# A change to a kernel

A Trainium2 kernel in raw Bass. Each change is traced through the code before it is run; then its result is given, and at the end why.

## The inputs

From the reference program:

~~~python
kernel_name = 'mk_early_fusion_d1_tok_img768_r4_a693d9'
~~~

The reference program's inputs, by name, type and shape:

~~~text
x: float32 [64, 12, 224, 224]
txt: float32 [64, 32, 192]
L0_tok_channel_weights: float32 [12, 192]
L0_attn_norm_scale: float32 [192]
L0_attn_norm_bias: float32 [192]
L0_attn_W_attn: float32 [192, 576]
L0_attn_b_attn: float32 [576]
L0_attn_W_proj: float32 [192, 192]
L0_attn_b_proj: float32 [192]
L0_attn_sinks: float32 [12]
L0_attn_rezero: float32 [1]
L0_ffn_gate_w: float32 [8, 192]
L0_ffn_w13: float32 [8, 1024, 192]
L0_ffn_w2: float32 [8, 192, 512]
L0_ffn_norm_w: float32 [8, 192]
~~~

## The kernel

This version passes the check below. Parts that the changes do not touch are left out, as marked.

~~~python
import math
from contextlib import ExitStack
import numpy as np
import concourse.bass as bass
from concourse import mybir
IMG, PATCH, CH = 224, 16, 12
SIDE = IMG // PATCH
HALF = PATCH // 2
GRP = 4
NG = CH // GRP
XP = GRP * SIDE * 2
XF = HALF * IMG
D = 192
HEADS, HD = 12, 16
PAIRS = HEADS // 2
TXT = 32
T = SIDE * SIDE + TXT
TT = T // 2
IMG1 = SIDE * SIDE - TT
C = D // 2
C1 = C + 1
E, TOPK, HID = 8, 2, 512
NEG = -1e30
FAR = 1 << 20
RW = 204
COL_W, COL_ID = D, D + E
LN_EPS, RMS_EPS = 1e-5, 1e-6
SUB = 4
ROWS = TT * SUB
def capacity(tokens):
    return int(math.ceil(1.25 * TOPK * tokens / E))
# ... lines 32 to 58 left out
    filler = np.zeros((TT, 2, 2, RW), np.uint32)
    for par in range(2):
# ... lines 61 to 77 left out
CONST_NAMES = ["cos", "sin", "ident", "mask_q0", "mask_q1", "mask_k", "sel", "split", "small",
               "before", "patch", "filler"]
class Batch:
    def __init__(self, half, par, lag=0):
        self.par = (par - lag) % 2
        self.half = half + (par - lag) // 2
        self.b = 2 * half + (par - lag)
    def ago(self, n):
        return Batch(self.half, self.par, n)
def wait(eng, sem, value):
    if not (isinstance(value, int) and value <= 0):
        eng.wait_ge(sem, value)
def hold(eng, sem, value, held):
    if not (isinstance(value, int) and value <= 0):
        eng.wait_ge(sem, value)
        eng.sem_inc(held, 1)
def build(nc, x, txt, chan_w, norm_scale, norm_bias, w_attn, b_attn, w_proj, b_proj, sinks,
          rezero, gate_t, w13_t, w2_t, norm_w_t, const, out):
    fp32, fp32r, bf16 = mybir.dt.float32, mybir.dt.float32r, mybir.dt.bfloat16
    u32 = mybir.dt.uint32
    ALU, ACT, AX = mybir.AluOpType, mybir.ActivationFunctionType, mybir.AxisListType
    B = x.shape[0]
    TOKENS = B * T
    CAP = capacity(TOKENS)
    SLOTS = E * CAP
    FILLS = CAP // T
    TILES = CAP // ROWS
    assert FILLS * T == CAP and TILES * ROWS == CAP and TILES % 2 == 0 and B % 2 == 0
    assert CAP % (2 * T) == 0
    moe_rows = nc.dram_tensor("moe_rows", [SLOTS + ROWS, RW], fp32).ap()
    ctx = ExitStack()
    with ctx:
        def sb(name, shape, dt=fp32):
            return ctx.enter_context(nc.sbuf_tensor(name, shape, dt))
        def sem(name):
            return ctx.enter_context(nc.semaphore(name))
        bank = [ctx.enter_context(nc.psum_tensor(f"bank{i}", [128, 512], fp32)) for i in range(8)]
# ... lines 115 to 125 left out
        before = sb("before", [TT, TT], bf16)
        ones = sb("ones", [TT, TT], bf16)
        patch = sb("patch", [XP, SIDE])
        filler = sb("filler", [TT, 2, 2, RW], u32)
# ... lines 130 to 197 left out
        taken = 0
        def view(parts, a, b):
            nonlocal taken
            taken += a * b
            assert taken <= 2 * NG * XF
            return arena[0:parts, taken - a * b:taken].rearrange("p (a b) -> p a b", a=a)
        w_raw = view(128, 2, 2 * HID)
        xr = [view(TT, SUB, RW) for _ in range(2)]
        z = view(TT, SUB, 256)
        act_g = view(128, 2, ROWS)
        hid = view(128, 4, ROWS)
        y = view(TT, SUB, D)
        ys = [view(TT, SUB, D) for _ in range(2)]
        nw = sb("nw", [128, 2])
        w_hi = [sb(f"w_hi{i}", [128, 2, 2 * HID], fp32r) for i in range(2)]
        w_lo = [sb(f"w_lo{i}", [128, 2, 2 * HID], fp32r) for i in range(2)]
        w_dn = [prob[:, 4 * D * i:4 * D * (i + 1)].rearrange("p (j n) -> p j n", j=4) for i in range(2)]
        sq = prob[0:TT, 8 * D:(8 + SUB) * D].rearrange("p (s n) -> p s n", s=SUB)
        ssum = sb("ssum", [TT, SUB])
        rms = sb("rms", [TT, SUB])
        rms2 = sb("rms2", [TT, SUB])
        za_hi = sb("za_hi", [128, ROWS], fp32r)
        za_lo = sb("za_lo", [128, ROWS], fp32r)
        zb_hi = sb("zb_hi", [128, ROWS], fp32r)
        zb = sb("zb", [128, ROWS], fp32r)
        w_slot = sb("w_slot", [TT, SUB])
        who = [sb(f"who{i}", [TT, SUB], u32) for i in range(2)]
        loaded = sem("loaded")
        staged = sem("staged")
        unstaged = sem("unstaged")
        cleared = sem("cleared")
        prepared = sem("prepared")
# ... lines 230 to 232 left out
        held = sem("held")
# ... lines 234 to 239 left out
        spare_set = sem("spare_set")
# ... lines 241 to 276 left out
        w_loaded = sem("w_loaded")
        w_rounded = sem("w_rounded")
        w_split = sem("w_split")
        rows_loaded = [sem(f"rows_loaded{i}") for i in range(2)]
        squared, rms_sum, rms_made, z_scaled, z_made = (sem(n) for n in ("squared", "rms_sum", "rms_made", "z_scaled", "z_made"))
        za_turned, zb_turned = sem("za_turned"), sem("zb_turned")
        za_rounded, zb_rounded = sem("za_rounded"), sem("zb_rounded")
        za_split, zb_split = sem("za_split"), sem("zb_split")
        gate_up = [sem(f"gate_up{j}") for j in range(4)]
        silued = sem("silued")
        hid_made = [sem(f"hid_made{j}") for j in range(4)]
        down = sem("down")
        y_added, y_weighted = sem("y_added"), sem("y_weighted")
        added = [sem(f"added{i}") for i in range(2)]
        N_SMALL = 21
        MASKS = 5
        def setup_sync(sp):
            for dst, src in (
                (cos[:, :, :], const["cos"]), (sin[:, :, :], const["sin"]), (ident[:, :], const["ident"]),
# ... lines 296 to 304 left out
            ):
                with nc.allow_non_contiguous_dma(reason="columns of a few vectors"):
                    sp.dma_start(dst, src).then_inc(loaded, 16)
            for g in range(NG):
                sp.dma_start(chan[:, g, :], chan_w[GRP * g:GRP * (g + 1), :].unsqueeze(1)
                             .to_broadcast([GRP, SIDE * 2, D])).then_inc(loaded, 16)
            sp.wait_ge(cleared, 1)
            sp.dma_start(w_out[0:C, :, :], w_proj.rearrange("(c p) n -> p c n", p=C)).then_inc(loaded, 16)
# ... lines 313 to 316 left out
            for n, (name, parts, width) in enumerate((("mask_q0", TT, 4 * TT), ("mask_q1", TT, 2 * T),
# ... lines 318 to 321 left out
                if len(src.shape) == 3:
                    src = src.rearrange("p a b -> p (a b)")
                sp.dma_start(staging[0:parts, 0:width], src).then_inc(staged, 16)
            sp.wait_ge(loaded, 16 * N_SMALL)
            sp.dma_start(out[TOKENS:TOKENS + ROWS, :].rearrange("(p s) n -> p s n", s=SUB),
                         filler[:, 0, 0, 0:D].bitcast(fp32).unsqueeze(1).to_broadcast([TT, SUB, D])
                         ).then_inc(spare_set, 16)
            sp.dma_start(moe_rows[SLOTS:SLOTS + ROWS, :].rearrange("(a p s) n -> p a (s n)", p=TT, s=2),
                         filler[:, 0:ROWS // T, :, :].bitcast(fp32).rearrange("p a s n -> p a (s n)")
                         ).then_inc(spare_set, 16)
            sp.wait_ge(folded, 1)
            sp.dma_start(w_qkv[C:C1, 1, :], b_fold[:, :]).then_inc(bias_placed, 16)
        x_img = x.rearrange("b (g c) (q r) w -> b (c q) g (r w)", g=NG, r=HALF)
        out_b = out[0:TOKENS, :].rearrange("(b t p) n -> b p t n", t=2, p=TT)
        rows_e = moe_rows[0:SLOTS, :].rearrange("(e f p s) n -> f p e (s n)", e=E, p=TT, s=2)
        def load_image(sp, at):
            wait(sp, x_pooled, NG * (at.b - 1))
            sp.dma_start(xin[at.par][:, :, :], x_img[at.b, :, :, :]).then_inc(x_loaded[at.par], 16)
        def load_text(sp, at):
            wait(sp, ln1_done, at.b - 1)
            wait(sp, h_kept, at.b - 1)
            sp.dma_start(h[at.par][IMG1:TT, 1, :], txt[at.b, :, :]).then_inc(txt_loaded[at.par], 16)
        def fill_slots(sp, at):
            wait(sp, filled[at.par], 16 * at.half)
            sp.dma_start(rows_e[at.b, :, :, :],
                         filler[:, at.par, :, :].bitcast(fp32).rearrange("p s n -> p (s n)")
                         .unsqueeze(1).to_broadcast([TT, E, 2 * RW])).then_inc(filled[at.par], 16)
        def store_h2(sp, at):
            sp.wait_ge(h2_made, at.b + 1)
            sp.dma_start(out_b[at.b, :, :, :], h2[at.par][:, :, :]).then_inc(h2_stored[at.par], 16)
        def setup_vector(dve):
            n = 0
            def done(ins):
                nonlocal n
                n += 1
                ins.then_inc(step0, 1)
            nc.vector.memset(sink_key[:, :], 0.0)
            nc.vector.memset(minus_half[:, :], -0.5)
            nc.vector.memset(w_out[:, :, :], 0.0).then_inc(cleared, 1)
            for tile in (w_qkv[C:C1, :, :], k_t[:, :, :, :].bitcast(fp32), q_t[:, :, :].bitcast(fp32),
                         shift[:, :, :], seen[:, :], val[0][:, :, :, :], val[1][:, :, :, :], row[0][:, :, :],
                         row[1][:, :, :]):
                nc.vector.memset(tile, 0.0)
            done(nc.vector.memset(ones[:, :], 1.0))
            dve.wait_ge(step0, n)
            for tile in (xn[:, :, :, C:C1], yn[:, :, :, C:C1], shift[:, :, 2 * HEADS:2 * HEADS + 2],
                         val[0][:, :, :, HD:HD + 1], val[1][:, :, :, HD:HD + 1]):
                nc.vector.memset(tile, 1.0)
            dve.wait_ge(loaded, 16 * N_SMALL)
            for k, (dst, parts, width) in enumerate((
                    (mask_q0[:, :, :], TT, 4 * TT), (mask_q1[:, :, :], TT, 2 * T), (mask_k[:, :, :], TT, 4 * TT),
                    (sel[:, :, :], 128, HEADS * (TT + 1)), (before[:, :], TT, TT))):
                dve.wait_ge(staged, 16 * (k + 1))
                src = staging[0:parts, 0:width]
                if len(dst.shape) == 3:
                    src = src.rearrange("p (a b) -> p a b", a=dst.shape[1])
                nc.vector.tensor_copy(dst, src).then_inc(unstaged, 1)
            nc.vector.tensor_copy(ident_r[:, :], ident[:, :])
            nc.vector.tensor_scalar(sink_tok[:, :], sink_tok[:, :], 4.0, None, ALU.mult)
            done(nc.vector.tensor_scalar(sink_ones[:, :], sink_key[:, :], 4.0, None, ALU.mult))
            nc.vector.tensor_copy(token[:, :], small[0:TT, 2 * E:2 * E + 2])
            dve.wait_ge(step0, n)
            done(nc.vector.tensor_copy(sink_hi[:, :], sink_ones[:, :]))
            dve.wait_ge(step0, n)
            done(nc.vector.scalar_tensor_tensor(out=sink_ones[:, :], in0=sink_hi[:, :].bitcast(fp32), scalar=split[:, 3:4],
                                                in1=sink_ones[:, :], op0=ALU.mult, op1=ALU.add))
            dve.wait_ge(step0, n)
            dve.wait_ge(unstaged, 4)
            sink_col = staging[:, 0:HEADS]
            dve.wait_ge(unstaged, 5)
            done(nc.vector.tensor_copy(sink_col, sel[:, :, TT:TT + 1].bitcast(fp32).rearrange("p a b -> p (a b)")))
            dve.wait_ge(step0, n)
            sink_at = sel[:, :, TT:TT + 1].rearrange("p a b -> p (a b)")
            done(nc.vector.tensor_tensor(sink_at, sink_ones[:, :], sink_col, ALU.add))
            dve.wait_ge(fold_done, 1)
            nc.vector.tensor_tensor(b_fold[:, 0:288], bank[0][0:1, 0:288], b_row[:, 0:288], ALU.add)
            nc.vector.tensor_tensor(b_fold[:, 288:576], bank[1][0:1, 0:288], b_row[:, 288:576],
                                    ALU.add).then_inc(folded, 1)
            for c in range(2):
                nc.vector.tensor_scalar(w_qkv[0:C, c, :], w_qkv[0:C, c, :], scale_col[:, c:c + 1], None, ALU.mult)
            nc.vector.tensor_scalar(w_out[:, :, :], w_out[:, :, :], rez[:, 0:1], None,
                                    ALU.mult).then_inc(prepared, 1)
            dve.wait_ge(prepared, 1)
            dve.wait_ge(step0, n)
        def setup_tensor(pe):
            pe.wait_ge(loaded, 16 * N_SMALL)
            for half in range(2):
                for c in range(2):
                    last = nc.tensor.matmul(bank[half][0:1, 0:288], bias_col[:, c:c + 1],
                                            w_qkv[0:C, c, 288 * half:288 * (half + 1)],
                                            start=(c == 0), stop=(c == 1))
            last.then_inc(fold_done, 1)
            pe.wait_ge(prepared, 1)
            pe.wait_ge(bias_placed, 16)
        TURNS = (0, 3, 1, 4, 2, 5)
        def pool_image(dve, at, g):
            if g == 0:
                dve.wait_ge(x_loaded[at.par], 16 * (at.half + 1))
                wait(dve, x_spread, at.b - 1)
            ins = nc.vector.tensor_reduce(
                pooled[at.par][:, g, :], xin[at.par][:, g, :].rearrange("p (r j c) -> p j r c", r=HALF, c=PATCH),
                AX.XY, ALU.add)
            ins.then_inc(x_pooled, 1)
        def norm1_stats(dve, at):
# ... lines 426 to 436 left out
            nc.vector.tensor_scalar(var1[:, :], mv1[:, :, 1:2].rearrange("p a b -> p (a b)"), LN_EPS, None,
                                    ALU.add).then_inc(ln1_step, 1)
        def norm1_apply(dve, at):
            n = at.b + 1
            dve.wait_ge(ln1_step, 4 * n)
            wait(dve, xn_turned, n - 1)
            for t in range(2):
                ins = nc.vector.tensor_scalar(xn[:, t, :, 0:C], h[at.par][:, t, :].rearrange("p (c k) -> p c k", c=2),
                                              mv1[:, t, 0:1], rstd1[:, t:t + 1], ALU.subtract, ALU.mult)
            ins.then_inc(ln1_done, 1)
        def rotate(dve, at, t):
            n = at.b + 1
            dve.wait_ge(qk_made[t], n)
            wait(dve, qk_rotated[t], 2 * at.b)
            src = bank[6 + t][0:TT, 0:2 * D]
            nc.vector.tensor_tensor(rot_c[:, t, :].rearrange("p (a k) -> p a k", k=8), src.rearrange("p (a k) -> p a k", k=8),
                                    cos[:, t, :].unsqueeze(1).to_broadcast([TT, 48, 8]), ALU.mult)
            nc.vector.tensor_tensor(rot_s[:, t, :].rearrange("p (a k) -> p a k", k=16), src.rearrange("p (a k) -> p a k", k=16),
                                    sin[:, t, :].unsqueeze(1).to_broadcast([TT, 24, 16]), ALU.mult).then_inc(qk_read[t], 1)
        def split_qk(dve, at, r):
            dve.wait_ge(qk_rounded, 6 * at.b + r + 1)
# ... lines 458 to 475 left out
        def max_scores(dve, at, k):
# ... lines 477 to 482 left out
            else:
                kk = k - 3
                dst, src = top[:, 1, 2 * kk:2 * kk + 2], bank[(k + 2) % 4][0:TT, 0:2 * T].rearrange("p (a n) -> p a n", a=2)
            nc.vector.tensor_reduce(dst, src, AX.X, ALU.max).then_inc(maxed[k], 1)
        def make_shift(dve, at):
            n = at.b + 1
# ... lines 489 to 496 left out
        def split_shift(dve, at):
            dve.wait_ge(shift_rounded, at.b + 1)
            nc.vector.scalar_tensor_tensor(out=shift_t[:, :], in0=shift_hi[:, :].bitcast(fp32), scalar=split[:, 2:3],
                                           in1=bank[5][:, 0:T], op0=ALU.mult, op1=ALU.add).then_inc(shift_ready, 1)
        def normalize(dve, at, t):
            n = at.b + 1
            dve.wait_ge(y_turned[t], n)
            src = bank[4 + t][0:TT, 0:3 * 128].rearrange("p (a k) -> p a k", k=32)
            nc.vector.reciprocal(rden[:, t, :], src[:, :, HD:HD + 1].rearrange("p a b -> p (a b)")).then_inc(den_ready, 1)
            dve.wait_ge(den_ready, 2 * at.b + t + 1)
            if t == 0:
# ... lines 508 to 512 left out
        def residual(dve, at):
            n = at.b + 1
            dve.wait_ge(projected, n)
            dve.wait_ge(h_kept, n)
            wait(dve, h2_stored[at.par], 16 * at.half)
            nc.vector.tensor_tensor(h2[at.par][:, :, :], bank[5][0:TT, 0:2 * D].rearrange("p (t n) -> p t n", t=2),
                                    h_keep[:, :, :], ALU.add).then_inc(h2_made, 1)
        def norm2_stats(dve, at):
            n = at.b + 1
# ... lines 522 to 530 left out
            nc.vector.tensor_scalar(var2[:, :], mv2[:, :, 1:2].rearrange("p a b -> p (a b)"), LN_EPS, None,
                                    ALU.add).then_inc(ln2_step, 1)
        def norm2_apply(dve, at):
            n = at.b + 1
            dve.wait_ge(ln2_step, 4 * n)
            wait(dve, scattered[at.par], 64 * at.half)
            for t in range(2):
                ins = nc.vector.tensor_scalar(row[at.par][:, t, 0:D], h2[at.par][:, t, :], mv2[:, t, 0:1], rstd2[:, t:t + 1],
                                              ALU.subtract, ALU.mult)
            ins.then_inc(ln2_done, 1)
        def choose(dve, at):
# ... lines 542 to 560 left out
            wait(dve, seen_counted, at.b)
            nc.vector.tensor_tensor(hot_sum[:, :, :], hot[:, :, 0, :], hot[:, :, 1, :], ALU.add).then_inc(hots_summed, 1)
        def weigh(dve, at):
            n = at.b + 1
# ... lines 565 to 602 left out
        def spread_patches(pool, at):
            wait(pool, h_summed, at.b)
            for g in range(NG):
                pool.wait_ge(x_pooled, NG * at.b + g + 1)
                ins = nc.gpsimd.tensor_tensor(spread[:, g, :].rearrange("p (i j) -> p i j", j=SIDE),
                                              pooled[at.par][:, g, :].unsqueeze(1).to_broadcast([XP, SIDE, SIDE]),
                                              patch[:, :].unsqueeze(2).to_broadcast([XP, SIDE, SIDE]), ALU.mult)
            ins.then_inc(x_spread, 1)
        def inverse_std(pool, at, var, rstd, ln_step):
            pool.wait_ge(ln_step, 4 * at.b + 3)
            nc.gpsimd.tensor_tensor(rstd[:, :], var[:, :], minus_half[:, 0:2], ALU.pow).then_inc(ln_step, 1)
# ... lines 614 to 624 left out
        def copy_h(act, at):
            n = at.b + 1
            act.wait_ge(h_summed, n)
            wait(act, ln1_done, at.b - 1)
            wait(act, h_kept, at.b - 1)
            nc.scalar.activation(h[at.par][:, 0, :], bank[6][0:TT, 0:D], ACT.Copy)
            nc.scalar.activation(h[at.par][0:IMG1, 1, :], bank[6][0:IMG1, D:2 * D], ACT.Copy).then_inc(h_copied, 1)
        def keep_h(act, at):
            act.wait_ge(h_copied, at.b + 1)
            act.wait_ge(txt_loaded[at.par], 16 * (at.half + 1))
            wait(act, h2_made, at.b)
            nc.scalar.activation(h_keep[:, :, :], h[at.par][:, :, :], ACT.Copy).then_inc(h_kept, 1)
        def copy_xn(act, at):
            act.wait_ge(xn_turned, at.b + 1)
            wait(act, v_made, at.b)
            nc.scalar.activation(xn_t[:, :, :], bank[7][0:C1, 0:2 * T].rearrange("p (c n) -> p c n", c=2),
                                 ACT.Copy).then_inc(xn_ready, 1)
        def copy_v(act, at):
            act.wait_ge(v_made, at.b + 1)
            wait(act, attended[2], at.b - 1)
            nc.scalar.activation(val[at.par][0:TT, :, :, 0:HD].rearrange("p t a k -> p (t a) k"),
                                 bank[6][0:TT, 0:2 * D].rearrange("p (a k) -> p a k", k=HD), ACT.Copy).then_inc(v_ready, 1)
        def round_qk(act, at, r):
            n = at.b + 1
            act.wait_ge(qk_turned[r], n)
            if r >= 2:
                act.wait_ge(qk_split[r - 2], n)
            else:
                wait(act, qk_split[r + 4], at.b)
            nc.scalar.activation(rounded[r % 2][:, :], bank[r % 4][:, 0:4 * TT], ACT.Copy).then_inc(qk_rounded, 1)
        def round_shift(act, at):
            act.wait_ge(shift_turned, at.b + 1)
            wait(act, shift_ready, at.b)
            nc.scalar.activation(shift_hi[:, :], bank[5][:, 0:T], ACT.Copy).then_inc(shift_rounded, 1)
# ... lines 659 to 671 left out
        def copy_y(act, at):
            act.wait_ge(attended[2], at.b + 1)
            wait(act, y_turned[1], at.b)
            nc.scalar.activation(y_t[:, 0:2, :], bank[4][:, 0:2 * T].rearrange("p (a n) -> p a n", a=2), ACT.Copy)
            nc.scalar.activation(y_t[:, 2, :], bank[5][:, 0:T], ACT.Copy).then_inc(y_copied, 1)
        def copy_yn(act, at):
            act.wait_ge(yn_turned, at.b + 1)
            wait(act, projected, at.b)
            nc.scalar.activation(yn_t[:, :, :], bank[4][0:C1, 0:2 * T].rearrange("p (c n) -> p c n", c=2),
                                 ACT.Copy).then_inc(yn_ready, 1)
        def copy_xf(act, at):
            act.wait_ge(xf_turned, at.b + 1)
            wait(act, gated, at.b)
            nc.scalar.activation(xf_t[:, :, :], bank[4][0:C, 0:2 * T].rearrange("p (c n) -> p c n", c=2),
                                 ACT.Copy).then_inc(xf_ready, 1)
        def exp_gap(act, at):
            act.wait_ge(gaps_made, at.b + 1)
            wait(act, weights_made, at.b)
            nc.scalar.activation(gexp[:, :], gap[:, :], ACT.Exp).then_inc(gate_exp, 1)
# ... lines 691 to 700 left out
        def turn_xn(pe, at):
            n = at.b + 1
            pe.wait_ge(ln1_done, n)
            wait(pe, qk_read[1], at.b)
            for c in range(2):
                for t in range(2):
                    ins = nc.tensor.transpose(bank[7][0:C1, T * c + TT * t:T * c + TT * (t + 1)], xn[:, t, c, :], ident[0:TT, 0:TT])
            ins.then_inc(xn_turned, 1)
        def make_qk(pe, at, t):
            n = at.b + 1
            pe.wait_ge(xn_ready, n)
            for c in range(2):
                ins = nc.tensor.matmul(bank[6 + t][0:TT, 0:2 * D], xn_t[:, c, TT * t:TT * (t + 1)], w_qkv[:, c, 0:2 * D],
                                       start=(c == 0), stop=(c == 1))
            ins.then_inc(qk_made[t], 1)
        def make_v(pe, at):
            n = at.b + 1
            pe.wait_ge(qk_read[0], n)
            for t in range(2):
                for c in range(2):
                    ins = nc.tensor.matmul(bank[6][0:TT, D * t:D * (t + 1)], xn_t[:, c, TT * t:TT * (t + 1)],
                                           w_qkv[:, c, 2 * D:3 * D], start=(c == 0), stop=(c == 1))
            ins.then_inc(v_made, 1)
# ... lines 724 to 762 left out
        def turn_shift(pe, at):
            n = at.b + 1
            pe.wait_ge(shift_made, n)
            wait(pe, h2_made, at.b)
            for t in range(2):
                ins = nc.tensor.transpose(bank[5][:, TT * t:TT * (t + 1)], shift[:, t, :], ident[0:TT, 0:TT])
            ins.then_inc(shift_turned, 1)
# ... lines 770 to 810 left out
        def after(at, n=1):
            return min(at.b + 1 + n, B) if isinstance(at.b, int) else at.b + 1 + n
        def turn_y(pe, at, t):
            n = at.b + 1
            if t == 0:
                pe.wait_ge(y_copied, n)
            for g in range(3):
                ins = nc.tensor.transpose(bank[4 + t][0:TT, 128 * g:128 * (g + 1)], y_t[:, g, TT * t:TT * (t + 1)], ident[:, :])
            ins.then_inc(y_turned[t], 1)
        def turn_yn(pe, at):
            n = at.b + 1
            pe.wait_ge(y_normed, 2 * n)
            for c in range(2):
                for t in range(2):
                    ins = nc.tensor.transpose(bank[4][0:C1, T * c + TT * t:T * c + TT * (t + 1)], yn[:, t, c, :], ident[0:TT, 0:TT])
            ins.then_inc(yn_turned, 1)
        def project(pe, at):
            n = at.b + 1
            pe.wait_ge(yn_ready, n)
            for t in range(2):
                for c in range(2):
                    ins = nc.tensor.matmul(bank[5][0:TT, D * t:D * (t + 1)], yn_t[:, c, TT * t:TT * (t + 1)], w_out[:, c, :],
                                           start=(c == 0), stop=(c == 1))
            ins.then_inc(projected, 1)
        def turn_xf(pe, at):
            n = at.b + 1
            pe.wait_ge(ln2_done, n)
            for c in range(2):
                for t in range(2):
                    ins = nc.tensor.transpose(bank[4][0:C, T * c + TT * t:T * c + TT * (t + 1)], row[at.par][:, t, C * c:C * (c + 1)],
                                              ident[0:TT, 0:TT])
            ins.then_inc(xf_turned, 1)
        def gate_logits(pe, at):
            n = at.b + 1
            pe.wait_ge(xf_ready, n)
            pe.wait_ge(shift_ready, after(at))
            for t in range(2):
                for c in range(2):
                    ins = nc.tensor.matmul(bank[5][0:TT, E * t:E * (t + 1)], xf_t[:, c, TT * t:TT * (t + 1)], gate[:, c, :],
                                           start=(c == 0), stop=(c == 1))
            ins.then_inc(gated, 1)
# ... lines 852 to 1004 left out
        PEEL = 6
        def steps(eng, step):
            def one(half, par, known):
                i = 2 * half + par if known else None
                step(eng, *(Batch(half, par, lag) if not known or 0 <= i - lag < B else None for lag in range(4)))
            for i in range(PEEL):
                one(i // 2, i % 2, True)
            with eng.Fori(PEEL // 2, B // 2) as half:
                one(half, 0, False)
                one(half, 1, False)
            for i in range(B, B + 3):
                one(i // 2, i % 2, True)
        def pass1_sync(sp):
            def one(half, par, fill, known=None):
                p, a, z = (Batch(half, par, lag) if known is None or 0 <= known - lag < B else None for lag in (0, 1, 3))
                if p:
                    load_image(sp, p)
                if a:
                    load_text(sp, a)
                if fill:
                    fill_slots(sp, p)
                if z:
                    store_h2(sp, z)
            for i in range(PEEL):
                one(i // 2, i % 2, i < FILLS, i)
            with sp.Fori(PEEL // 2, FILLS // 2) as half:
                one(half, 0, True)
                one(half, 1, True)
            with sp.Fori(FILLS // 2, B // 2) as half:
                one(half, 0, False)
                one(half, 1, False)
            for i in range(B, B + 3):
                one(i // 2, i % 2, False, i)
# ... lines 1038 to 1061 left out
        def scatter_waits(pool, z, fill):
            if fill or (fill is None and z.b < FILLS):
                pool.wait_ge(filled[z.par], 16 * (z.half + 1))
            else:
                pool.wait_ge(filled[z.par], 16 * (FILLS // 2))
            scatter_rows(pool, z)
        def scatter_rows(pool, at):
            pool.wait_ge(row_whole, at.b + 1)
            hold(pool, routed, at.b + 1, held)
            for t in range(2):
                for k in range(TOPK):
                    nc.gpsimd.indirect_dma_start(
                        out=moe_rows[0:SLOTS, :],
                        out_offset=bass.IndirectOffsetOnAxis(ap=slot[at.par][:, 2 * t + k:2 * t + k + 1], axis=0),
                        in_=row[at.par][:, t, :], in_offset=None, bounds_check=SLOTS - 1, oob_is_err=False,
                    ).then_inc(scattered[at.par], 16)
        rows_n = moe_rows.rearrange("(n p s) w -> n p s w", p=TT, s=SUB)
        def load_expert(sp, e):
            sp.wait_ge(w_split, e) if not isinstance(e, int) or e else None
            if not isinstance(e, int) or e:
                sp.wait_ge(down, TILES * (e - 1)) if not isinstance(e, int) or e > 1 else None
            for dst, src in ((w_raw[:, 0, :], w13_t[e, 0:128, :]), (w_raw[0:64, 1, :], w13_t[e, 128:D, :]),
                             (w_raw[64:128, 1, :], w13_t[e, 128:D, :]),
                             (nw[:, 0:1], norm_w_t[e, 0:128, :]), (nw[0:64, 1:2], norm_w_t[e, 128:D, :]),
                             (nw[64:128, 1:2], norm_w_t[e, 128:D, :])):
                sp.dma_start(dst, src).then_inc(w_loaded, 16)
        def load_down(sp, e, par):
            sp.dma_start(w_dn[par][:, :, :], w2_t[e, :, :].rearrange("(j p) n -> p j n", p=128)).then_inc(w_loaded, 16)
        def load_rows(sp, n, par, pair):
            wait(sp, y_weighted, n - 1)
            wait(sp, z_made, n - 1)
            sp.dma_start(xr[par][:, :, :], rows_n[n, :, :, :]).then_inc(rows_loaded[par], 16)
        def round_expert(act, e, par):
            act.wait_ge(w_loaded, 112 * (e + 1))
            wait(act, down, TILES * (e - 1))
            for c in range(2):
                ins = nc.scalar.activation(w_hi[par][:, c, :], w_raw[:, c, :], ACT.Copy, scale=nw[:, c:c + 1])
            ins.then_inc(w_rounded, 1)
        def split_expert(dve, e, par):
            dve.wait_ge(w_rounded, e + 1)
            for c in range(2):
                ins = nc.vector.scalar_tensor_tensor(out=w_lo[par][:, c, :], in0=w_raw[:, c, :], scalar=nw[:, c:c + 1],
                                                     in1=w_hi[par][:, c, :].bitcast(fp32), op0=ALU.mult, op1=ALU.subtract)
            ins.then_inc(w_split, 1)
        def square_rows(act, n, par, pair):
            act.wait_ge(rows_loaded[par], 16 * (pair + 1))
            wait(act, rms_sum, n)
            for s in range(SUB):
                ins = nc.scalar.activation(sq[:, s, :], xr[par][:, s, 0:D], ACT.Square, accum_out=ssum[:, s:s + 1])
            ins.then_inc(squared, 1)
        def make_z(dve, n, par):
            dve.wait_ge(squared, n + 1)
            nc.vector.tensor_scalar(rms[:, :], ssum[:, :], 1.0 / D, RMS_EPS / 4.0, ALU.mult, ALU.add).then_inc(rms_sum, 1)
            dve.wait_ge(rms_made, n + 1)
            wait(dve, zb_turned, n)
            for s in range(SUB):
                ins = nc.vector.tensor_scalar(z[:, s, 0:D], xr[par][:, s, 0:D], rms2[:, s:s + 1], None, ALU.mult)
            ins.then_inc(z_scaled, 1)
            dve.wait_ge(z_scaled, n + 1)
            nc.vector.tensor_copy(z[:, :, D:256], z[:, :, 128:D]).then_inc(z_made, 1)
        def turn_z(pe, n):
            pe.wait_ge(z_made, n + 1)
            wait(pe, za_split, n)
            wait(pe, zb_split, n)
            for s in range(SUB):
                ins = nc.tensor.transpose(bank[4][:, TT * s:TT * (s + 1)], z[:, s, 0:128], ident[0:TT, 0:TT])
            ins.then_inc(za_turned, 1)
            for s in range(SUB):
                ins = nc.tensor.transpose(bank[5][:, TT * s:TT * (s + 1)], z[:, s, 128:256], ident[0:TT, 0:TT])
            ins.then_inc(zb_turned, 1)
        def round_z(act, n):
            act.wait_ge(za_turned, n + 1)
            nc.scalar.activation(za_hi[:, :], bank[4][:, 0:ROWS], ACT.Copy).then_inc(za_rounded, 1)
            act.wait_ge(zb_turned, n + 1)
            nc.scalar.activation(zb_hi[:, :], bank[5][:, 0:ROWS], ACT.Copy).then_inc(zb_rounded, 1)
        def split_z(dve, n):
            dve.wait_ge(za_rounded, n + 1)
            nc.vector.tensor_tensor(za_lo[:, :], bank[4][:, 0:ROWS], za_hi[:, :].bitcast(fp32), ALU.subtract).then_inc(za_split, 1)
            dve.wait_ge(zb_rounded, n + 1)
            nc.vector.tensor_copy(zb[0:64, :], zb_hi[0:64, :].bitcast(fp32))
            nc.vector.tensor_tensor(zb[64:128, :], bank[5][64:128, 0:ROWS], zb_hi[64:128, :].bitcast(fp32),
                                    ALU.subtract).then_inc(zb_split, 1)
        def expert_up(pe, n, e_par, j):
            if j == 0:
                pe.wait_ge(za_split, n + 1)
# ... lines 1147 to 1160 left out
            ins.then_inc(gate_up[j], 1)
        def silu(act, n, j):
            act.wait_ge(gate_up[j], n + 1)
            if j >= 2:
                act.wait_ge(hid_made[j - 2], n + 1)
            else:
                wait(act, hid_made[j + 2], n)
            nc.scalar.activation(act_g[:, j % 2, :], bank[2 * (j % 2)][:, 0:ROWS], ACT.Silu).then_inc(silued, 1)
        def make_hid(dve, n, j):
            dve.wait_ge(silued, 4 * n + j + 1)
            if j == 0:
                wait(dve, down, n)
            nc.vector.tensor_tensor(hid[:, j, :], bank[2 * (j % 2) + 1][:, 0:ROWS], act_g[:, j % 2, :], ALU.mult).then_inc(hid_made[j], 1)
        def expert_down(pe, n, e_par):
            wait(pe, y_added, n)
            for j in range(4):
                pe.wait_ge(hid_made[j], n + 1)
                for s in range(SUB):
                    ins = nc.tensor.matmul(bank[6 + s // 2][0:TT, D * (s % 2):D * (s % 2 + 1)], hid[:, j, TT * s:TT * (s + 1)],
                                           w_dn[e_par][:, j, :], start=(j == 0 and s % 2 == 0), stop=(j == 3),
                                           skip_group_check=True)
            ins.then_inc(down, 1)
        def weigh_rows(dve, n, par, pair, e):
            dve.wait_ge(down, n + 1)
            wait(dve, added[par], 16 * SUB * pair)
            for s in range(0, SUB, 2):
                ins = nc.vector.tensor_tensor(y[:, s:s + 2, :], bank[6 + s // 2][0:TT, 0:2 * D].rearrange("p (s n) -> p s n", s=2),
                                              xr[par][:, s:s + 2, 0:D], ALU.add)
            nc.vector.tensor_copy(w_slot[:, :].unsqueeze(2), xr[par][:, :, bass.ds(COL_W + e, 1)])
            nc.vector.tensor_copy(who[par][:, :].unsqueeze(2), xr[par][:, :, COL_ID:COL_ID + 1].bitcast(u32)).then_inc(y_added, 1)
            dve.wait_ge(y_added, n + 1)
            for s in range(SUB):
                ins = nc.vector.tensor_scalar(ys[par][:, s, :], y[:, s, :], w_slot[:, s:s + 1], None, ALU.mult)
            ins.then_inc(y_weighted, 1)
        def inverse_rms(pool, n):
            pool.wait_ge(rms_sum, n + 1)
            nc.gpsimd.tensor_tensor(rms2[:, :], rms[:, :], minus_half[:, 0:SUB], ALU.pow).then_inc(rms_made, 1)
        def add_rows(pool, n, par, pair):
            pool.wait_ge(y_weighted, n + 1)
            if par:
                hold(pool, added[0], 16 * SUB * (pair + 1), held)
            else:
                hold(pool, added[1], 16 * SUB * pair, held)
            for s in range(SUB):
                nc.gpsimd.indirect_dma_start(
                    out=out[:, :], out_offset=bass.IndirectOffsetOnAxis(ap=who[par][:, s:s + 1], axis=0),
                    in_=ys[par][:, s, :], in_offset=None, bounds_check=TOKENS + ROWS - 1, oob_is_err=True,
                    compute_op=ALU.add).then_inc(added[par], 16)
        PT = TILES // 2
        def over_tiles(eng, tile, between=None):
            def expert(e, e_par):
                def pair_of(k):
                    pair = e * PT + k
                    for par in range(2):
                        tile(2 * pair + par, e, e_par, par, pair)
                pair_of(0)
                if between:
                    between(e + 1, 1 - e_par)
                with eng.Fori(1, PT) as k:
                    pair_of(k)
            expert(0, 0)
            expert(1, 1)
            with eng.Fori(1, E // 2) as e2:
                expert(2 * e2, 0)
                expert(2 * e2 + 1, 1)
        def ahead(n, par, pair):
            return n + 1, 1 - par, pair + par
        block = ctx.enter_context(nc.Block())
        @block.sync
        def _(sp):
            setup_sync(sp)
            pass1_sync(sp)
            sp.wait_ge(x_pooled, NG * B)
            sp.wait_ge(attended[2], B)
            load_expert(sp, 0)
            load_down(sp, 0, 0)
            for par in range(2):
                sp.wait_ge(scattered[par], 64 * (B // 2))
            load_rows(sp, 0, 0, 0)
            def tile(n, e, e_par, par, pair):
                n1, par1, pair1 = ahead(n, par, pair)
                sp.wait_ge(z_made, n)
                sp.wait_ge(y_weighted, n)
                sp.dma_start(xr[par1][:, :, :], rows_n[n1, :, :, :]).then_inc(rows_loaded[par1], 16)
            def between(e, par):
                hold(sp, w_split, e, held)
                hold(sp, down, TILES * (e - 1), held)
                for dst, src in ((w_raw[:, 0, :], w13_t[e, 0:128, :]), (w_raw[0:64, 1, :], w13_t[e, 128:D, :]),
                                 (w_raw[64:128, 1, :], w13_t[e, 128:D, :]),
                                 (nw[:, 0:1], norm_w_t[e, 0:128, :]), (nw[0:64, 1:2], norm_w_t[e, 128:D, :]),
                                 (nw[64:128, 1:2], norm_w_t[e, 128:D, :]),
                                 (w_dn[par][:, :, :], w2_t[e, :, :].rearrange("(j p) n -> p j n", p=128))):
                    sp.dma_start(dst, src).then_inc(w_loaded, 16)
            over_tiles(sp, tile, between)
        @block.gpsimd
        def _(pool):
            pool.wait_ge(prepared, 1)
            pass1_gpsimd(pool)
            for par in range(2):
                pool.wait_ge(h2_stored[par], 16 * (B // 2))
            pool.wait_ge(spare_set, 32)
            inverse_rms(pool, 0)
            def tile(n, e, e_par, par, pair):
                inverse_rms(pool, n + 1)
                add_rows(pool, n, par, pair)
            over_tiles(pool, tile)
            for par in range(2):
                pool.wait_ge(added[par], 16 * SUB * E * PT)
        @block.vector
        def _(dve):
            setup_vector(dve)
            steps(dve, step_vector)
            split_expert(dve, 0, 0)
            make_z(dve, 0, 0)
            split_z(dve, 0)
            def tile(n, e, e_par, par, pair):
                n1, par1, pair1 = ahead(n, par, pair)
                make_hid(dve, n, 0)
                make_hid(dve, n, 1)
                make_z(dve, n1, par1)
                make_hid(dve, n, 2)
                make_hid(dve, n, 3)
                split_z(dve, n1)
                weigh_rows(dve, n, par, pair, e)
            over_tiles(dve, tile, lambda e, par: split_expert(dve, e, par))
        @block.scalar
        def _(act):
            act.wait_ge(prepared, 1)
            steps(act, step_scalar)
            round_expert(act, 0, 0)
            square_rows(act, 0, 0, 0)
            round_z(act, 0)
            def tile(n, e, e_par, par, pair):
                n1, par1, pair1 = ahead(n, par, pair)
                silu(act, n, 0)
                silu(act, n, 1)
                square_rows(act, n1, par1, pair1)
                silu(act, n, 2)
                silu(act, n, 3)
                round_z(act, n1)
            over_tiles(act, tile, lambda e, par: round_expert(act, e, par))
        @block.tensor
        def _(pe):
            setup_tensor(pe)
            steps(pe, step_tensor)
            pe.wait_ge(w_split, 1)
            turn_z(pe, 0)
            def tile(n, e, e_par, par, pair):
                if par == 0:
                    pe.wait_ge(w_split, e + 1)
                for j in range(4):
                    expert_up(pe, n, e_par, j)
                turn_z(pe, n + 1)
                expert_down(pe, n, e_par)
            over_tiles(pe, tile)
def kernel(**inputs):
    import concourse.bacc as bacc
    from concourse.bass_utils import run_bass_kernel_spmd
    def host(name):
        return np.asarray(inputs[name])
# ... lines 1321 to 1339 left out
    for name, a in list(arrays.items()) + [("const_" + k, v) for k, v in fixed.items()]:
        a = np.ascontiguousarray(a)
        feeds[f"in_{name}"] = a
        aps[name] = nc.dram_tensor(f"in_{name}", a.shape, mybir.dt.from_np(a.dtype), kind="ExternalInput").ap()
    out = nc.dram_tensor("out", [tokens + ROWS, D], mybir.dt.float32, kind="ExternalOutput").ap()
# ... lines 1345 to 1348 left out
~~~

## The check

Each version is built for the chip and then run in the instruction-level simulator with its race detector on. The run must end, and the outputs must be finite and agree with the reference within bounds. A version can fail by a data race, a semaphore race, a deadlock, NaN or inf, wrong values, a read of memory that it has not written, or a refusal by the build. The simulator fills memory that was never written with NaN and refuses most reads of bytes that still belong to an earlier tile.

## Change 1, to the kernel above

~~~diff
--- before.py
+++ after.py
@@ -104,7 +104,7 @@
     TILES = CAP // ROWS
     assert FILLS * T == CAP and TILES * ROWS == CAP and TILES % 2 == 0 and B % 2 == 0
     assert CAP % (2 * T) == 0
-    moe_rows = nc.dram_tensor("moe_rows", [SLOTS + ROWS, RW], fp32).ap()
+    moe_rows = nc.dram_tensor("moe_rows", [SLOTS + 2 * ROWS, RW], fp32).ap()
     ctx = ExitStack()
     with ctx:
         def sb(name, shape, dt=fp32):
@@ -206,7 +206,7 @@
         z = view(TT, SUB, 256)
         act_g = view(128, 2, ROWS)
         hid = view(128, 4, ROWS)
-        y = view(TT, SUB, D)
+        xw = view(TT, SUB, D)
         ys = [view(TT, SUB, D) for _ in range(2)]
         nw = sb("nw", [128, 2])
         w_hi = [sb(f"w_hi{i}", [128, 2, 2 * HID], fp32r) for i in range(2)]
@@ -220,7 +220,7 @@
         za_lo = sb("za_lo", [128, ROWS], fp32r)
         zb_hi = sb("zb_hi", [128, ROWS], fp32r)
         zb = sb("zb", [128, ROWS], fp32r)
-        w_slot = sb("w_slot", [TT, SUB])
+        w_slot = [sb(f"w_slot{i}", [TT, SUB]) for i in range(2)]
         who = [sb(f"who{i}", [TT, SUB], u32) for i in range(2)]
         loaded = sem("loaded")
         staged = sem("staged")
@@ -286,7 +286,7 @@
         silued = sem("silued")
         hid_made = [sem(f"hid_made{j}") for j in range(4)]
         down = sem("down")
-        y_added, y_weighted = sem("y_added"), sem("y_weighted")
+        numbered, x_weighted, y_weighted = sem("numbered"), sem("x_weighted"), sem("y_weighted")
         added = [sem(f"added{i}") for i in range(2)]
         N_SMALL = 21
         MASKS = 5
@@ -326,9 +326,9 @@
             sp.dma_start(out[TOKENS:TOKENS + ROWS, :].rearrange("(p s) n -> p s n", s=SUB),
                          filler[:, 0, 0, 0:D].bitcast(fp32).unsqueeze(1).to_broadcast([TT, SUB, D])
                          ).then_inc(spare_set, 16)
-            sp.dma_start(moe_rows[SLOTS:SLOTS + ROWS, :].rearrange("(a p s) n -> p a (s n)", p=TT, s=2),
-                         filler[:, 0:ROWS // T, :, :].bitcast(fp32).rearrange("p a s n -> p a (s n)")
-                         ).then_inc(spare_set, 16)
+            sp.dma_start(moe_rows[SLOTS:SLOTS + 2 * ROWS, :].rearrange("(a p s) n -> p a (s n)", p=TT, s=2),
+                         filler[:, 0, :, :].bitcast(fp32).rearrange("p s n -> p (s n)").unsqueeze(1)
+                         .to_broadcast([TT, 2 * ROWS // T, 2 * RW])).then_inc(spare_set, 16)
             sp.wait_ge(folded, 1)
             sp.dma_start(w_qkv[C:C1, 1, :], b_fold[:, :]).then_inc(bias_placed, 16)
         x_img = x.rearrange("b (g c) (q r) w -> b (c q) g (r w)", g=NG, r=HALF)
@@ -1076,20 +1076,14 @@
                         in_=row[at.par][:, t, :], in_offset=None, bounds_check=SLOTS - 1, oob_is_err=False,
                     ).then_inc(scattered[at.par], 16)
         rows_n = moe_rows.rearrange("(n p s) w -> n p s w", p=TT, s=SUB)
-        def load_expert(sp, e):
-            sp.wait_ge(w_split, e) if not isinstance(e, int) or e else None
-            if not isinstance(e, int) or e:
-                sp.wait_ge(down, TILES * (e - 1)) if not isinstance(e, int) or e > 1 else None
+        def load_expert(sp, e, par):
             for dst, src in ((w_raw[:, 0, :], w13_t[e, 0:128, :]), (w_raw[0:64, 1, :], w13_t[e, 128:D, :]),
                              (w_raw[64:128, 1, :], w13_t[e, 128:D, :]),
                              (nw[:, 0:1], norm_w_t[e, 0:128, :]), (nw[0:64, 1:2], norm_w_t[e, 128:D, :]),
-                             (nw[64:128, 1:2], norm_w_t[e, 128:D, :])):
+                             (nw[64:128, 1:2], norm_w_t[e, 128:D, :]),
+                             (w_dn[par][:, :, :], w2_t[e, :, :].rearrange("(j p) n -> p j n", p=128))):
                 sp.dma_start(dst, src).then_inc(w_loaded, 16)
-        def load_down(sp, e, par):
-            sp.dma_start(w_dn[par][:, :, :], w2_t[e, :, :].rearrange("(j p) n -> p j n", p=128)).then_inc(w_loaded, 16)
-        def load_rows(sp, n, par, pair):
-            wait(sp, y_weighted, n - 1)
-            wait(sp, z_made, n - 1)
+        def load_rows(sp, n, par):
             sp.dma_start(xr[par][:, :, :], rows_n[n, :, :, :]).then_inc(rows_loaded[par], 16)
         def round_expert(act, e, par):
             act.wait_ge(w_loaded, 112 * (e + 1))
@@ -1110,8 +1104,6 @@
                 ins = nc.scalar.activation(sq[:, s, :], xr[par][:, s, 0:D], ACT.Square, accum_out=ssum[:, s:s + 1])
             ins.then_inc(squared, 1)
         def make_z(dve, n, par):
-            dve.wait_ge(squared, n + 1)
-            nc.vector.tensor_scalar(rms[:, :], ssum[:, :], 1.0 / D, RMS_EPS / 4.0, ALU.mult, ALU.add).then_inc(rms_sum, 1)
             dve.wait_ge(rms_made, n + 1)
             wait(dve, zb_turned, n)
             for s in range(SUB):
@@ -1119,6 +1111,22 @@
             ins.then_inc(z_scaled, 1)
             dve.wait_ge(z_scaled, n + 1)
             nc.vector.tensor_copy(z[:, :, D:256], z[:, :, 128:D]).then_inc(z_made, 1)
+        def mean_square(dve, n):
+            dve.wait_ge(squared, n + 1)
+            nc.vector.tensor_scalar(rms[:, :], ssum[:, :], 1.0 / D, RMS_EPS / 4.0, ALU.mult, ALU.add).then_inc(rms_sum, 1)
+        def take_numbers(dve, n, par, pair, e):
+            wait(dve, added[par], 16 * SUB * pair)
+            dve.wait_ge(rows_loaded[par], 16 * (pair + 1))
+            hold(dve, y_weighted, n - 1, held)
+            nc.vector.tensor_copy(w_slot[par][:, :].unsqueeze(2), xr[par][:, :, bass.ds(COL_W + e, 1)])
+            nc.vector.tensor_copy(who[par][:, :].unsqueeze(2),
+                                  xr[par][:, :, COL_ID:COL_ID + 1].bitcast(u32)).then_inc(numbered, 1)
+        def weigh_x(act, n, par):
+            act.wait_ge(numbered, n + 1)
+            wait(act, y_weighted, n)
+            for s in range(SUB):
+                ins = nc.scalar.activation(xw[:, s, :], xr[par][:, s, 0:D], ACT.Copy, scale=w_slot[par][:, s:s + 1])
+            ins.then_inc(x_weighted, 1)
         def turn_z(pe, n):
             pe.wait_ge(z_made, n + 1)
             wait(pe, za_split, n)
@@ -1172,7 +1180,7 @@
                 wait(dve, down, n)
             nc.vector.tensor_tensor(hid[:, j, :], bank[2 * (j % 2) + 1][:, 0:ROWS], act_g[:, j % 2, :], ALU.mult).then_inc(hid_made[j], 1)
         def expert_down(pe, n, e_par):
-            wait(pe, y_added, n)
+            wait(pe, y_weighted, n)
             for j in range(4):
                 pe.wait_ge(hid_made[j], n + 1)
                 for s in range(SUB):
@@ -1180,23 +1188,20 @@
                                            w_dn[e_par][:, j, :], start=(j == 0 and s % 2 == 0), stop=(j == 3),
                                            skip_group_check=True)
             ins.then_inc(down, 1)
-        def weigh_rows(dve, n, par, pair, e):
+        def weigh_rows(dve, n, par):
             dve.wait_ge(down, n + 1)
-            wait(dve, added[par], 16 * SUB * pair)
-            for s in range(0, SUB, 2):
-                ins = nc.vector.tensor_tensor(y[:, s:s + 2, :], bank[6 + s // 2][0:TT, 0:2 * D].rearrange("p (s n) -> p s n", s=2),
-                                              xr[par][:, s:s + 2, 0:D], ALU.add)
-            nc.vector.tensor_copy(w_slot[:, :].unsqueeze(2), xr[par][:, :, bass.ds(COL_W + e, 1)])
-            nc.vector.tensor_copy(who[par][:, :].unsqueeze(2), xr[par][:, :, COL_ID:COL_ID + 1].bitcast(u32)).then_inc(y_added, 1)
-            dve.wait_ge(y_added, n + 1)
+            dve.wait_ge(x_weighted, n + 1)
             for s in range(SUB):
-                ins = nc.vector.tensor_scalar(ys[par][:, s, :], y[:, s, :], w_slot[:, s:s + 1], None, ALU.mult)
+                ins = nc.vector.scalar_tensor_tensor(
+                    out=ys[par][:, s, :], in0=bank[6 + s // 2][0:TT, D * (s % 2):D * (s % 2 + 1)], scalar=w_slot[par][:, s:s + 1],
+                    in1=xw[:, s, :], op0=ALU.mult, op1=ALU.add)
             ins.then_inc(y_weighted, 1)
         def inverse_rms(pool, n):
             pool.wait_ge(rms_sum, n + 1)
             nc.gpsimd.tensor_tensor(rms2[:, :], rms[:, :], minus_half[:, 0:SUB], ALU.pow).then_inc(rms_made, 1)
         def add_rows(pool, n, par, pair):
             pool.wait_ge(y_weighted, n + 1)
+            pool.wait_ge(numbered, n + 1)
             if par:
                 hold(pool, added[0], 16 * SUB * (pair + 1), held)
             else:
@@ -1212,12 +1217,14 @@
                 def pair_of(k):
                     pair = e * PT + k
                     for par in range(2):
-                        tile(2 * pair + par, e, e_par, par, pair)
+                        next_e = e + 1 if par and isinstance(k, int) and k == PT - 1 else e
+                        tile(2 * pair + par, e, e_par, par, pair, next_e)
                 pair_of(0)
                 if between:
                     between(e + 1, 1 - e_par)
-                with eng.Fori(1, PT) as k:
+                with eng.Fori(1, PT - 1) as k:
                     pair_of(k)
+                pair_of(PT - 1)
             expert(0, 0)
             expert(1, 1)
             with eng.Fori(1, E // 2) as e2:
@@ -1232,25 +1239,20 @@
             pass1_sync(sp)
             sp.wait_ge(x_pooled, NG * B)
             sp.wait_ge(attended[2], B)
-            load_expert(sp, 0)
-            load_down(sp, 0, 0)
+            load_expert(sp, 0, 0)
             for par in range(2):
                 sp.wait_ge(scattered[par], 64 * (B // 2))
-            load_rows(sp, 0, 0, 0)
-            def tile(n, e, e_par, par, pair):
-                n1, par1, pair1 = ahead(n, par, pair)
-                sp.wait_ge(z_made, n)
-                sp.wait_ge(y_weighted, n)
-                sp.dma_start(xr[par1][:, :, :], rows_n[n1, :, :, :]).then_inc(rows_loaded[par1], 16)
+            for par in range(2):
+                load_rows(sp, par, par)
+            def tile(n, e, e_par, par, pair, next_e):
+                sp.wait_ge(z_made, n + 1)
+                sp.wait_ge(x_weighted, n + 1)
+                sp.wait_ge(numbered, n + 1)
+                load_rows(sp, n + 2, par)
             def between(e, par):
                 hold(sp, w_split, e, held)
                 hold(sp, down, TILES * (e - 1), held)
-                for dst, src in ((w_raw[:, 0, :], w13_t[e, 0:128, :]), (w_raw[0:64, 1, :], w13_t[e, 128:D, :]),
-                                 (w_raw[64:128, 1, :], w13_t[e, 128:D, :]),
-                                 (nw[:, 0:1], norm_w_t[e, 0:128, :]), (nw[0:64, 1:2], norm_w_t[e, 128:D, :]),
-                                 (nw[64:128, 1:2], norm_w_t[e, 128:D, :]),
-                                 (w_dn[par][:, :, :], w2_t[e, :, :].rearrange("(j p) n -> p j n", p=128))):
-                    sp.dma_start(dst, src).then_inc(w_loaded, 16)
+                load_expert(sp, e, par)
             over_tiles(sp, tile, between)
         @block.gpsimd
         def _(pool):
@@ -1260,8 +1262,9 @@
                 pool.wait_ge(h2_stored[par], 16 * (B // 2))
             pool.wait_ge(spare_set, 32)
             inverse_rms(pool, 0)
-            def tile(n, e, e_par, par, pair):
-                inverse_rms(pool, n + 1)
+            inverse_rms(pool, 1)
+            def tile(n, e, e_par, par, pair, next_e):
+                inverse_rms(pool, n + 2)
                 add_rows(pool, n, par, pair)
             over_tiles(pool, tile)
             for par in range(2):
@@ -1270,18 +1273,22 @@
         def _(dve):
             setup_vector(dve)
             steps(dve, step_vector)
+            mean_square(dve, 0)
+            make_z(dve, 0, 0)
             split_expert(dve, 0, 0)
-            make_z(dve, 0, 0)
             split_z(dve, 0)
-            def tile(n, e, e_par, par, pair):
+            take_numbers(dve, 0, 0, 0, 0)
+            mean_square(dve, 1)
+            def tile(n, e, e_par, par, pair, next_e):
                 n1, par1, pair1 = ahead(n, par, pair)
                 make_hid(dve, n, 0)
-                make_hid(dve, n, 1)
                 make_z(dve, n1, par1)
-                make_hid(dve, n, 2)
-                make_hid(dve, n, 3)
+                for j in range(1, 4):
+                    make_hid(dve, n, j)
                 split_z(dve, n1)
-                weigh_rows(dve, n, par, pair, e)
+                take_numbers(dve, n1, par1, pair1, next_e)
+                mean_square(dve, n + 2)
+                weigh_rows(dve, n, par)
             over_tiles(dve, tile, lambda e, par: split_expert(dve, e, par))
         @block.scalar
         def _(act):
@@ -1290,14 +1297,15 @@
             round_expert(act, 0, 0)
             square_rows(act, 0, 0, 0)
             round_z(act, 0)
-            def tile(n, e, e_par, par, pair):
+            square_rows(act, 1, 1, 0)
+            def tile(n, e, e_par, par, pair, next_e):
                 n1, par1, pair1 = ahead(n, par, pair)
                 silu(act, n, 0)
-                silu(act, n, 1)
-                square_rows(act, n1, par1, pair1)
-                silu(act, n, 2)
-                silu(act, n, 3)
-                round_z(act, n1)
+                weigh_x(act, n, par)
+                for j in range(1, 4):
+                    silu(act, n, j)
+                round_z(act, n + 1)
+                square_rows(act, n + 2, par, pair + 1)
             over_tiles(act, tile, lambda e, par: round_expert(act, e, par))
         @block.tensor
         def _(pe):
@@ -1305,7 +1313,7 @@
             steps(pe, step_tensor)
             pe.wait_ge(w_split, 1)
             turn_z(pe, 0)
-            def tile(n, e, e_par, par, pair):
+            def tile(n, e, e_par, par, pair, next_e):
                 if par == 0:
                     pe.wait_ge(w_split, e + 1)
                 for j in range(4):
~~~

### Trace

1. The diff, in order:
   - `moe_rows` grows from SLOTS+ROWS to SLOTS+2*ROWS rows.
   - The arena view `y` becomes `xw`, same shape. `w_slot` becomes two tiles.
   - Semaphore `y_added` goes; `numbered` and `x_weighted` come.
   - The spare fill covers 2*ROWS rows, broadcast from `filler[:, 0, :, :]`.
   - `load_expert` takes `par` and includes `w_dn`; `load_down` goes; `load_rows` loses its waits.
   - `make_z` loses the mean square, which becomes `mean_square`. `take_numbers` (DVE) and `weigh_x` (ACT) are new.
   - `expert_down` waits on `y_weighted`. `weigh_rows` becomes `scalar_tensor_tensor` from PSUM. `add_rows` also waits on `numbered`.
   - `over_tiles` peels the last pair and passes `next_e`.
   - SP loads two row blocks ahead; pool, DVE and ACT follow in a new order.

2. Sizes. T = 196+32 = 228, TT = 114, ROWS = 456 = 2T. The spare destination has 912 rows, so "(a p s)" with p=114, s=2 gives a=4, equal to `2 * ROWS // T`. Both sides are [114, 4, 408]; `fill_slots` uses the same source view form. With N = E*TILES, `rows_n` has N+2 blocks. SP's last tile runs `load_rows(sp, n + 2, par)` with n = N-1, block N+1, the last one. In bounds.

3. Loop counts. CAP = 71.25B; the assertions make FILLS = 0.3125B a multiple of four, so B is a multiple of 64. At B=64, TILES=10 and PT=5: `Fori(1, PT - 1)` runs k=1..3, then k=4 is peeled, and `pair_of(0)` does not satisfy k == PT-1. Each tile appears once. Larger B makes PT larger, so the loop is never empty.

4. Does `next_e` select the right column? At tile n, DVE numbers tile n+1. Only k=4, par=1 crosses into the next expert, and there `next_e` is e+1. For the last expert it is 8, column 192+8 = 200, inside RW=204. That is the id column of spare block N read as fp32; `weigh_x` and `weigh_rows` never run for N, so its value reaches nothing. Part of the filling of `filler` is left out, but all its words start as zeros.

5. Is a spare block loaded before it is filled? Load N is in SP's tile N-2 after `sp.wait_ge(z_made, n + 1)`. `z_made` follows `rms_made`, and pool issues its first inverse only after `pool.wait_ge(spare_set, 32)`. That chain closes it. Blocks 0 and 1 lie within SLOTS and follow the two `scattered` waits.

6. Start-up by hand. SP loads blocks 0 and 1 with one `rows_loaded` semaphore each. ACT: `round_expert`, `square_rows(0)` gives squared=1. DVE: `mean_square(0)` gives rms_sum=1; pool gives rms_made=1; `make_z(0)` gives z_made=1; `split_expert` gives w_split=1. PE turns z(0), ACT rounds, DVE splits. `take_numbers(0)` skips the zero and negative waits and gives numbered=1. ACT's `square_rows(1)` needs rms_sum>=1 and gives squared=2; `mean_square(1)` gives rms_sum=2; pool's `inverse_rms(1)` gives rms_made=2. No cycle. PE's first write to banks 4 and 5 still follows w_split=1, hence after both DVE's and ACT's pass 1.

7. Tile n, the blocking waits:
   - ACT `weigh_x(n)`: numbered n+1 and y_weighted n, both from DVE's tile n-1.
   - SP tile n: z_made n+1 and numbered n+1 from DVE's tile n-1, x_weighted n+1 from ACT just above. It loads n+2.
   - DVE `make_z(n+1)`: rms_made n+2 from pool's tile n-1, whose rms_sum n+2 came from DVE's tile n-1.
   - PE turns z(n+1); ACT `round_z(n+1)`, then `square_rows(n+2)`, needing the load above and rms_sum n+2.
   - DVE `take_numbers(n+1)` needs the add of tile n-1, already issuable by pool because y_weighted n and numbered n are met.
   - DVE `mean_square(n+2)` needs squared n+3 from that ACT step; then pool's `inverse_rms(n+2)` proceeds, and `weigh_rows(n)` needs down n+1, whose own wait is only y_weighted n.

   Every edge points to an earlier place. In the last tile n=N-1 the same chain consumes block N+1 and stops.

8. Can `between` block? SP enters it after tile 1 of expert e, needing w_split e+1 and down TILES*e. x_weighted for that tile already implied y_weighted of earlier tiles, hence those downs. ACT's `round_expert` and DVE's `split_expert` follow tile 1, and the load of local tile 3 has been issued before. The seven DMAs still raise `w_loaded` by 112. Clear.

9. Reuse of `xr[par]`. Readers of block n are `square_rows`, `make_z`, `weigh_x`, `take_numbers`. z_made n+1 implies the square (through squared, rms_sum, rms_made) and the scaling (through `dve.wait_ge(z_scaled, n + 1)`). x_weighted n+1 and numbered n+1 cover the other two; `weigh_rows` no longer reads `xr`. So one load per `rows_loaded` semaphore is in flight and no later increment can meet an earlier wait; the DMA warning in the Trainium skill's "DMA: Bandwidth & Descriptors" about two transfers sharing a semaphore does not bite.

10. Is the single `rms`/`rms2`/`ssum` overwritten early? `mean_square(n+2)` follows `make_z(n+1)`, which waited rms_made n+2, so pool has read `rms`. `inverse_rms(n+2)` follows rms_sum n+3, issued after the z_scaled wait of n+1, so `rms2` is read. `square_rows(n+2)` waits rms_sum n+2, so `ssum` is read.

11. `w_slot`, `who`, `ys`. `take_numbers(n+1)` holds on y_weighted n, meaning `weigh_rows(n-1)` finished, and that had waited x_weighted n. So both readers of `w_slot[par1]` are done. `added[par1]` covers `who`: for par=0 it is 64*pair, the add of tile n-1; for par=1, added[0] at 64*(pair+1), again n-1. The same wait, taken a tile ahead on DVE, protects `ys[par]` before `weigh_rows`. Further increments of that `added` need a later y_weighted, so all four DMAs are counted. `who` reaches pool by `pool.wait_ge(numbered, n + 1)`.

12. Does DVE read `w_slot` stale as a scalar? The Trainium skill's "VectorE: DVE Perf Modes" warns that the DRAIN after every DVE op does not protect a same-engine read. Here `dve.wait_ge(x_weighted, n + 1)` follows ACT's wait on numbered n+1, so the write has completed.

13. `xw` is rewritten after y_weighted n, its reader. Legality: `weigh_rows` takes one PSUM tensor, one SBUF tensor and an SBUF scalar, all from partition 0, writing fp32 SBUF. `weigh_x` has an ACT Copy with a [114,1] scale; `round_expert` has one with a [128,1] scale. The result (down + x)*w equals down*w + x*w up to rounding.

14. PSUM. Banks 6 and 7 are read after down n+1 and rewritten after y_weighted n+1, which replaces the removed `y_added`. The bank 0 to 3 waits are partly in `expert_up`, left out. The moved `make_hid` calls keep j order and their silued counts. `held` gains increments from DVE; no printed line waits on it.

15. Weighed: no fault found. The riskiest new access is `take_numbers` overwriting `w_slot` and `who` a tile ahead, closed by `hold(dve, y_weighted, n - 1, held)` and the `added` wait. The remaining doubt lies in the unseen part of `expert_up` and in the builder. The forecast is a pass.

Verdict before the run: it passes the check (chance of passing: 87 in 100).

### Result

The version passed the check.

## Why change 1 passed

A near version failed with a semaphore race:

~~~text
SemaphoreRace: The program ends on core 0 but no engine of the core is ordered after these semaphore increments. Wait for each on core 0 before the program ends (a plain Pool drain also waits for Pool's own DMAs):
  semaphore $225 rows_loaded1: SP (I-641) (incremented it to 656)
~~~

From that version to this one (the hunks that bear on the fault; 4 others are left out):

~~~diff
--- before.py
+++ after.py
@@ -1296,12 +1298,13 @@
             square_rows(act, 0, 0, 0)
             round_z(act, 0)
+            square_rows(act, 1, 1, 0)
             def tile(n, e, e_par, par, pair, next_e):
                 n1, par1, pair1 = ahead(n, par, pair)
-                square_rows(act, n1, par1, pair1)
                 silu(act, n, 0)
                 weigh_x(act, n, par)
                 for j in range(1, 4):
                     silu(act, n, j)
-                round_z(act, n1)
+                round_z(act, n + 1)
+                square_rows(act, n + 2, par, pair + 1)
             over_tiles(act, tile, lambda e, par: round_expert(act, e, par))
         @block.tensor
~~~

The riskiest place is the end of the pipeline. SP's `load_rows(sp, n + 2, par)` runs two blocks ahead, so the final tiles load two spare blocks that no weighing uses.

In the near version ACT ran `square_rows(act, n1, par1, pair1)`. Its DVE lines are not printed, but the message shows that no wait there covered the last load. With 80 tiles, the last block that anyone waited for was 80, on `rows_loaded0`. Block 81 raised `rows_loaded1` for the 41st time, to 41 × 16 = 656, and no wait followed. The message names exactly that increment.

Here `square_rows(act, n + 2, par, pair + 1)` keeps it right. In the last tile, n = 79, par = 1 and pair = 39, so `act.wait_ge(rows_loaded[par], 16 * (pair + 1))` receives pair 40 and waits for 656. `mean_square(dve, n + 2)` and `inverse_rms(pool, n + 2)` then carry that block on through DVE and Pool.

The deciding rule comes from the message: each such increment needs an engine ordered after it before the program ends. The original kernel loaded only one block ahead, and its `square_rows` on `n1` waited for that load. What the unawaited load would do on a chip is not run.

The trace in hindsight. One clause of step 7 was false: `expert_down` does not wait on y_weighted n alone, since it also has `pe.wait_ge(hid_made[j], n + 1)` for each j. DVE makes those earlier in the same tile, so the step's conclusion stands. Step 7 decided it: "In the last tile n=N-1 the same chain consumes block N+1 and stops" is the wait that the near version lacked, though the trace read it as freedom from deadlock and never asked about increments left unawaited at program end. Step 15 ranked the overwrite in `take_numbers` as riskiest instead. Steps 9 to 11 recount correctly: the reuse of `xr`, `rms`, `w_slot` and `who` is ordered by printed waits. Step 14 rested partly on the left-out lines of `expert_up`, and step 4 partly on left-out filling of `filler`; the pass settles both for the simulator. The same pass shows that the added increments of `held` draw no report.

To carry over. When a prefetch is deepened by a stage, take the last trip and check that some engine still waits for every load it issues, the blocks past the last used one included. A load that nobody consumes can fail as a semaphore race at program end.
